# A change to a kernel

A Trainium2 kernel in raw Bass. Each change is traced through the code before it is run; then its result is given, and at the end why.

## The inputs

From the reference program:

~~~python
kernel_name = 'mk_hybrid_d1_jaxref_r4_2c368b'
~~~

The reference program's inputs, by name, type and shape:

~~~text
L0_attn_a_x: float32 [1, 2048, 512]
L0_attn_a_Wq: float32 [512, 512]
L0_attn_a_Wk: float32 [512, 512]
L0_attn_a_Wv: float32 [512, 512]
L0_attn_a_Wo: float32 [512, 512]
L0_attn_b_Wq: float32 [512, 2048]
L0_attn_b_Wk: float32 [512, 2048]
L0_attn_b_Wv: float32 [512, 2048]
L0_attn_b_conv_q_w: float32 [2048, 4]
L0_attn_b_conv_q_b: float32 [2048]
L0_attn_b_conv_k_w: float32 [2048, 4]
L0_attn_b_conv_k_b: float32 [2048]
L0_attn_b_conv_v_w: float32 [2048, 4]
L0_attn_b_conv_v_b: float32 [2048]
L0_attn_b_Wfa: float32 [512, 128]
L0_attn_b_Wfb: float32 [128, 2048]
L0_attn_b_A_log: float32 [16]
L0_attn_b_dt_bias: float32 [2048]
L0_attn_b_Wb: float32 [512, 16]
L0_attn_b_Wga: float32 [512, 128]
L0_attn_b_Wgb: float32 [128, 2048]
L0_attn_b_o_norm_w: float32 [128]
L0_attn_b_Wo: float32 [2048, 512]
L0_ffn_Wg: float32 [512, 8]
L0_ffn_bg: float32 [8]
L0_ffn_Wgate: float32 [6, 512, 256]
L0_ffn_bgate: float32 [6, 256]
L0_ffn_Wup: float32 [6, 512, 256]
L0_ffn_bup: float32 [6, 256]
L0_ffn_Wdown: float32 [6, 256, 512]
L0_ffn_bdown: float32 [6, 512]
L0_ffn_Ws_up: float32 [512, 512]
L0_ffn_bs_up: float32 [512]
L0_ffn_Ws_down: float32 [512, 512]
L0_ffn_bs_down: float32 [512]
~~~

## The kernel

This version passes the check below. Parts that the changes do not touch are left out, as marked.

~~~python
from contextlib import ExitStack, contextmanager
import concourse.bass as bass
from concourse import mybir
F32 = mybir.dt.float32
I32 = mybir.dt.int32
ALU = mybir.AluOpType
ACT = mybir.ActivationFunctionType
AX = mybir.AxisListType
P = 128
T = 2048
D = 512
NT = T // P
KC = D // P
EPS = 1e-5
NR = 6
NE = 8
FH = 256
HC = FH // P
SC = D // P
FT = 512
FN = T // FT
H = 16
HJ = 4
HE = 2
HU = HJ * HE
HG = H // HU
C = 32
TT = 256
TN = T // TT
RB = TT // P
HALO = 3
CH = TT // C
NG = HE * CH
HB = C // 2
LEVELS = 5
KEPS = 1e-6
UNITS = TN * HG
SLOTS = CH
PROJ = 3 * HU
RING = 6
JOB_BANKS = (4, 5, 6, 7)
K_ID, K_ONE, K_JM, K_MASK, K_EPS5, K_EPS6, K_JLT = 0, 128, 256, 260, 452, 453, 454
K_N = 518
D_EYE, D_ROW, D_M0 = 0, 256, 512
D_N = 514
# ... lines 46 to 67 left out
def delta_constants():
    import numpy as np
    c = np.zeros((P, D_N), np.float32)
    p = np.arange(P)
    c[:, D_EYE:D_EYE + HB * HB] = np.eye(HB, dtype=np.float32).reshape(-1)
    for m in range(8):
        c[:, D_ROW + m * C + m] = 1.0
    c[:, D_M0] = p % C < HB
    c[:, D_M0 + 1] = p % C >= HB
    return c
class Order:
    def __init__(self, eng, sem, base=0):
        self.eng, self.sem, self.base, self.n = eng, sem, base, 0
    def done(self, ins):
        ins.then_inc(self.sem, 1)
        self.n += 1
        return self.n
    def wait(self, n=None):
        self.eng.wait_ge(self.sem, self.base + (self.n if n is None else n))
@contextmanager
def stage_semaphores(nc):
    used = []
    def sem(name):
        used.append(nc.alloc_semaphore(name=name))
        return used[-1]
    yield sem
    nc.clear_and_free_semaphores(used)
    nc.all_engine_barrier()
def norm_stage(nc, tag, x_sb, xnt, ps, cst, gram=False, source=None, constants_from=None, ahead=None, store_to=None):
    with ExitStack() as c2:
        sem = c2.enter_context(stage_semaphores(nc))
        sb = lambda n, s: c2.enter_context(nc.sbuf_tensor(tag + n, s, F32))
# ... lines 100 to 103 left out
        xn = sb("xn", [P, 2, D])
        order = sem(tag + "dve_order")
        var_ready = sem(tag + "var_ready")
        std_ready = sem(tag + "std_ready")
# ... lines 108 to 113 left out
        with nc.Block() as block:
# ... lines 115 to 131 left out
            def _(dve):
                o = Order(dve, order)
                for i in range(NT):
                    if source is not None and i % 4 == 0:
# ... lines 136 to 156 left out
            def _(act):
                if constants_from is not None:
                    act.wait_ge(const_in, 16)
                act.wait_ge(var_ready, 1)
                act.activation(rstd[:, :], mv[:, :, 1], ACT.Sqrt, bias=cst[:, K_EPS5:K_EPS5 + 1]).then_inc(std_ready, 1)
                with act.Fori(0, NT // 2, 1) as ii:
                    for b in range(2):
                        i = ii * 2 + b
                        act.wait_ge(xn_read[b], ii + 1)
                        act.activation(xnt[:, :, bass.ds(i * P, P)],
                                       ps[:, b, :].rearrange("p (k t) -> p k t", k=KC), ACT.Copy).then_inc(bank_free[b], 1)
# ... lines 168 to 187 left out
def attention_stage(nc, x_sb, xnt, ps, cst, dram, ahead):
    with ExitStack() as c2:
        sem = c2.enter_context(stage_semaphores(nc))
        sb = lambda n, s: c2.enter_context(nc.sbuf_tensor("at_" + n, s, F32))
# ... lines 192 to 194 left out
        w_in = {n: sem("at_in_" + n) for n in w}
        g_upper, g_turned, g_ready, t1_ps, t1_ready, s_ps, neg_max, exp_ready, p_ready, r1_ps, r1_ready, m_ps, m_ready, order = (
            sem("at_" + n) for n in ("g_upper", "g_turned", "g_ready", "t1_ps", "t1_ready", "s_ps", "neg_max", "exp_ready", "p_ready",
                                     "r1_ps", "r1_ready", "m_ps", "m_ready", "order"))
        y_ps = [sem(f"at_y_ps{b}") for b in range(4)]
        y_read = [sem(f"at_y_read{b}") for b in range(4)]
        with nc.Block() as block:
            @block.sync
            def _(sp):
                for n in ("wk", "wq", "wo", "wvt"):
                    sp.dma_start(w[n][:, :, :], dram[n].rearrange("(k p) n -> p k n", p=P)).then_inc(w_in[n], 16)
                ahead(sp)
            @block.tensor
            def _(pe):
                def product(banks, lhs, rhs, signal):
                    for e in range(KC):
                        for k in range(KC):
                            last = pe.matmul(ps[:, banks + e, :], lhs[:, k, e * P:(e + 1) * P], rhs[:, k, :],
                                             start=(k == 0), stop=(k == KC - 1))
                        last.then_inc(signal, 1)
# ... lines 215 to 262 left out
            def _(dve):
                o = Order(dve, order)
                for e in range(KC):
                    dve.wait_ge(s_ps, e + 1)
# ... lines 267 to 278 left out
def ffn_stage(nc, tag, x_sb, xnt, ps, cst, dram, store_to, wg, wu, wgu_in):
    with ExitStack() as c2:
        sem = c2.enter_context(stage_semaphores(nc))
        sb = lambda n, s: c2.enter_context(nc.sbuf_tensor(tag + n, s, F32))
# ... lines 283 to 301 left out
        cmp_a, cmp_b = (wb[:, 0, 2 * n:2 * n + 2, :].rearrange("p a (b c d) -> p (a b) c d", c=NE, d=NE) for n in range(2))
        names = ("w_in", "wr_in", "wd_in", "wsu_in", "wsd_in", "wt_out", "order", "logits_ps", "logits_max",
                 "exp_ready", "probs_ready", "wt_ps", "wt_ready", "acc_ps", "acc_read", "stored", "gated")
        (w_in, wr_in, wd_in, wsu_in, wsd_in, wt_out, order, logits_ps, logits_max, exp_ready, probs_ready, wt_ps,
         wt_ready, acc_ps, acc_read, stored, gated) = (sem(tag + n) for n in names)
        up_ps, gate_ready, hid_ready, hid_read = ([sem(tag + f"{n}{b}") for b in range(2)]
# ... lines 308 to 310 left out
        NU = len(units)
        ALL = FN * NU
        routed = lambda v: NR * HC * (v // NU) + max(v % NU - SC, 0)
        wt_dram = nc.dram_tensor(tag + "weights_by_expert", [NT, NE, P], F32).ap()
        x_dram = store_to.rearrange("(n p) d -> n p d", p=P)
        with nc.Block() as block:
# ... lines 317 to 328 left out
                def spread(s):
                    if s >= 2:
                        for b in range(2):
                            sp.wait_ge(hid_ready[b], (s - 1) * NU // 2)
                    for n in range(NR):
                        sp.dma_start(wb[:, s % 2, n, :].rearrange("p (i t) -> p i t", t=P),
                                     wt_dram[4 * s:4 * s + 4, n, :].unsqueeze(0).broadcast_to([P, 4, P])).then_inc(wb_in[s % 2][n], 16)
# ... lines 336 to 426 left out
            def _(dve):
                o = Order(dve, order)
                step = lambda ins: (o.done(ins), o.wait())
                dve.wait_ge(wr_in, 32)
# ... lines 431 to 448 left out
                step(dve.reciprocal(sm[:, :], sm[:, :]))
                step(dve.tensor_tensor(pw[:, :, :], pw[:, :, :], sm[:, :].unsqueeze(2).broadcast_to([P, NT, NE]),
                                       ALU.mult))
                dve.memset(pw[:, :, NR:NR + 1], 1.0).then_inc(probs_ready, 1)
                dve.wait_ge(wt_ps, 1)
                dve.tensor_copy(wtp[:, :], ps[:, 3, 0:P]).then_inc(wt_ready, 1)
                for v in range(ALL):
                    s, (n, c) = v // NU, units[v % NU]
                    b = v % 2
                    if n < NR:
                        dve.wait_ge(up_ps[b], v // 2 + 1)
                        dve.wait_ge(gate_ready[b], (routed(v) - b) // 2 + 1)
                        dve.scalar_tensor_tensor(act_g[:, b, :], ps[:, 2 * b + 1, :], bu[:, n * HC + c:n * HC + c + 1],
                                                 act_g[:, b, :], ALU.add, ALU.mult).then_inc(gated, 1)
                        if c == 0:
                            dve.wait_ge(wb_in[s % 2][n], 16 * (s // 2 + 1))
                        dve.wait_ge(gated, routed(v) + 1)
                        dve.wait_ge(hid_read[b], v // 2)
                        dve.tensor_tensor(hid[:, b, :], act_g[:, b, :], wb[:, s % 2, n, :], ALU.mult).then_inc(hid_ready[b], 1)
                    if v % NU == 0 and s > 0 or v == ALL - 1:
                        e = s - 1 if v < ALL - 1 else s
                        for i in range(4):
                            dve.wait_ge(acc_ps, 4 * e + i + 1)
                            dve.tensor_tensor(x_sb[:, e * 4 + i, :], ps[:, 4 + i, :], x_sb[:, e * 4 + i, :],
                                              ALU.add).then_inc(acc_read, 1)
def main_jobs(k, sl):
    if sl in (3, 4):
        jobs = [("rows", k - 1, i, q) for q in (2 * sl - 6, 2 * sl - 5) for i in range(RB)]
    else:
        unit, first = {0: (k + 1, 8), 1: (k + 1, 12), 2: (k + 1, 16), 5: (k + 1, 20), 6: (k + 2, 0), 7: (k + 2, 4)}[sl]
        jobs = [("proj", unit, first + n, 0) for n in range(4)]
    return [(j[:3], j[3]) for j in jobs if 0 <= j[1] < UNITS]
def short_jobs(k, sl, at):
    w, w2, p = k + 1, k + 2, k - 1
    table = {(0, "long"): [("vrow", k, 1)], (0, "inner"): [("vrow", k, 2)], (0, "split"): [("vrow", k, 3)],
             (1, "inner"): [("gate", p, 0), ("gate", p, 1)], (1, "split"): [("gate", p, 2)], (1, "end"): [("gate", p, 3)],
             (2, "long"): [("turn", p, 0), ("turn", p, 1)], (2, "inner"): [("turn", p, 2)], (2, "split"): [("turn", p, 3)],
             (3, "states"): [("level", w, 0)], (3, "long"): [("level", w, 1)], (3, "end"): [("level", w, 2)],
             (4, "states"): [("sums", w, 0)], (4, "long"): [("level", w, 3)], (4, "end"): [("level", w, 4)],
             (5, "long"): [("level", w, 5)],
             (6, "long"): [("krow", w, 0), ("dec", w2, 0)], (6, "inner"): [("krow", w, 1), ("dec", w2, 1)],
             (6, "split"): [("dec", w2, 2)], (6, "end"): [("dec", w2, 3)],
             (7, "states"): [("cross", w, 0)], (7, "long"): [("krow", w, 2)], (7, "inner"): [("krow", w, 3), ("corner", w, 0)],
             (7, "end"): [("vrow", w, 0)]}
    once = {(1, "end"): ("beta", w, 0), (3, "split"): ("ga", w, 0), (4, "split"): ("fa", w2, 0)}.get((sl, at))
    jobs = [once] if once and once[1] % HG == 0 else []
    return [j for j in jobs + table.get((sl, at), []) if 0 <= j[1] < UNITS]
def place_jobs():
    order = []
    for k in range(-2, UNITS + 1):
        for sl in range(SLOTS):
            main = [j for j, _ in main_jobs(k, sl)]
            order += short_jobs(k, sl, "states") + main[0:2] + short_jobs(k, sl, "long") + short_jobs(k, sl, "inner")
            order += main[2:3] + short_jobs(k, sl, "split") + main[3:4] + short_jobs(k, sl, "end")
    last = {job: n for n, job in enumerate(order)}
    ends, used, place = {b: -1 for b in JOB_BANKS}, {b: 0 for b in JOB_BANKS}, {}
    for job in order:
        if job not in place:
            bank = min(JOB_BANKS, key=lambda b: ends[b])
            place[job] = (bank, used[bank])
            used[bank] += 1
            ends[bank] = last[job]
    return place
def delta_stage(nc, x_in, x_out, xnt_dram, ps, cst, d):
    with ExitStack() as c2:
        sem = c2.enter_context(stage_semaphores(nc))
        sb = lambda n, s: c2.enter_context(nc.sbuf_tensor("dl_" + n, s, F32))
        dcs = sb("dconst", [P, D_N])
        xt = sb("xt", [P, 2, KC, HALO + TT])
        xr = sb("xr", [P, RB, D])
        wab = sb("wab", [P, KC, 2 * P + H])
        wfb = sb("wfb", [P, HU * P])
        wgb = sb("wgb", [P, HU * P])
        wo = sb("wo", [P, 2, 2, D])
        wq = sb("wqkv", [P, RING, KC, P])
        par = sb("par", [P, H, 17])
        nega = sb("nega", [P, H])
        onw = sb("onw", [P, 1])
        qkv = sb("qkv", [P, 3, NG, HJ, C])
        dec = sb("dec", [P, NG, HJ, C])
        kq2 = sb("kq", [P, 2, 2, NG, HJ, C])
        kkt2 = sb("kkt", [P, 2, NG, P])
        val2 = sb("val", [P, 2, NG, P])
        amat2 = sb("amat", [P, 2, NG, 2, C])
        zd2 = sb("zd", [P, 2, NG, C])
        state = sb("state", [P, H, P])
        alt = sb("alt", [P, HU, P])
        sdec = sb("sdec", [P, HJ, HE, P])
        tot2 = sb("tot", [P, 2, NG, HJ])
        fa = sb("fa", [P, TT])
# ... lines 539 to 555 left out
        KK, QQ, VV = 0, 1, 2
# ... lines 557 to 577 left out
        KPS, UPS, OPS = 0, 1, 2
# ... lines 579 to 582 left out
        b_dram = nc.dram_tensor("betas", [H, TT], F32).ap()
        names = """const_ready wab_in par_in onw_in dc_in kps r_ready u_ps u_ready s_ps s_read sd_ready o_ps o_read o_squared tapped
            q_silu k_silu v_silu k_square q_square softplus_abs softplus_exp softplus_ln series near_ready softplus_sum decay_ready
            decayed late left early_keys tot_ready roots kap_ready blocks_ready solved halves z_ready ofac_var ofac_std ofac_ready
            scaled beta_out beta_in xt_in wfb_in wgb_in wo_read x_loaded x_stored nega_ready act_order dve_order
            pool_order""".split()
        s = {n: sem("dl_" + n) for n in names}
        full = {b: sem(f"dl_full{b}") for b in JOB_BANKS}
# ... lines 591 to 593 left out
        def wait_full(eng, *job):
            bank, n = place[job]
            eng.wait_ge(full[bank], n + 1)
        def wait_read(eng, *job):
            bank, n = place[job]
            eng.wait_ge(read[bank], n + 1)
        with nc.Block() as block:
            @block.sync
            def _(sp):
                def load_proj(n):
                    u, i = n // PROJ, n % PROJ
                    if n >= RING:
                        wait_full(sp, "proj", (n - RING) // PROJ, (n - RING) % PROJ)
                    sp.dma_start(wq[:, n % RING], d["dw_qkv"][u % HG, i]).then_inc(w_in[n % RING], 16)
                def load_wo(n):
                    if n >= 4 * UNITS:
                        return
                    u, q = (n - 2) // 4, (n - 2) % 4
                    if n >= 2 and q == 3:
                        wait_full(sp, "rows", u, RB - 1)
                    elif n >= 2:
                        sp.wait_ge(s["wo_read"], 3 * u + q + 1)
                    sp.dma_start(wo[:, n % 2], d["dwo"][n % (4 * HG)]).then_inc(wo_in[n % 2], 16)
# ... lines 617 to 630 left out
                for k in range(-2, UNITS + 1):
                    w, w2, p = k + 1, k + 2, k - 1
                    for sl in range(SLOTS):
                        for job, q in main_jobs(k, sl):
# ... lines 635 to 658 left out
                        if sl == 6 and 0 <= p < UNITS and p % HG == HG - 1:
# ... lines 660 to 663 left out
                            if p < UNITS - 1:
                                sp.wait_ge(s["x_stored"], 16 * (i + 1))
                                sp.dma_start(xr[:], x_in[i + 1]).then_inc(s["x_loaded"], 16)
                        if sl == 7 and 0 <= w2 < UNITS - 1:
                            wait_full(sp, "dec", w2, 3)
                            sp.dma_start(wfb[:], d["dwfb"][(w2 + 1) % HG]).then_inc(s["wfb_in"], 16)
                sp.wait_ge(s["x_stored"], 16 * TN)
            @block.gpsimd
            def _(pool):
# ... lines 673 to 678 left out
                def series(u):
                    pool.wait_ge(s["softplus_exp"], u + 1)
                    if u > 0:
                        pool.wait_ge(s["softplus_sum"], u)
                    for n, c in enumerate((1.0 / 3.0, -0.5, 1.0)):
                        if n == 0:
                            pool.tensor_scalar(poly[:, :], all_w, -0.25, c, ALU.mult, ALU.add).then_inc(s["series"], 1)
                        else:
                            pool.wait_ge(s["series"], 6 * u + 2 * n)
                            pool.tensor_scalar(poly[:, :], poly[:, :], c, None, ALU.add).then_inc(s["series"], 1)
                        pool.wait_ge(s["series"], 6 * u + 2 * n + 1)
                        pool.tensor_tensor(poly[:, :], poly[:, :], all_w, ALU.mult).then_inc(s["series"], 1)
                def near_zero(u):
                    if u >= 2:
                        pool.wait_ge(s["o_ps"], SLOTS * (u - 1))
                    pool.tensor_scalar(flat(kq(u)[:, 1]), all_w, 2.0 ** -6, None, ALU.is_lt).then_inc(s["near_ready"], 1)
                def o_scale(u):
                    pool.wait_ge(s["ofac_ready"], u + 1)
                    for n in range(4):
                        gs = slice(CH * (n % HE) + 4 * (n // HE), CH * (n % HE) + 4 * (n // HE) + 4)
                        pool.tensor_tensor(val(u)[:, gs, :], val(u)[:, gs, :], ofac[:, gs].unsqueeze(2).broadcast_to([P, 4, P]),
                                           ALU.mult).then_inc(s["scaled"], 1)
                def decayed(u, a):
                    pool.wait_ge(s["q_silu" if a == QQ else "k_silu"], u + 1)
                    pool.wait_ge(s["decay_ready"], u + 1)
                    pool.tensor_tensor(flat(kq(u)[:, a]), flat(qkv[:, a]), flat(dec[:]), ALU.mult).then_inc(s["decayed"], 1)
# ... lines 705 to 732 left out
                for k in range(-2, UNITS + 1):
                    w, w2, p = k + 1, k + 2, k - 1
                    prep, ahead, post = 0 <= w < UNITS, 0 <= w2 < UNITS, 0 <= p < UNITS
                    if prep:
                        near_zero(w)
# ... lines 738 to 745 left out
                    if ahead:
                        series(w2)
            @block.scalar
            def _(act):
# ... lines 750 to 757 left out
                def decay_state(k, sl):
                    n = SLOTS * k + sl
                    if sl == 0:
                        act.wait_ge(s["tot_ready"], k + 1)
                    if n > 0:
                        act.wait_ge(s["s_read"], n)
                    for e in range(HE):
                        for j in range(HJ):
                            last = act.activation(sdec[:, j, e, :], heads_state(k, sl)[:, HJ * e + j, :], ACT.Copy,
                                                  scale=tot(k)[:, CH * e + sl, j:j + 1])
                    last.then_inc(s["sd_ready"], 1)
                def take_o(u, sl):
                    n = SLOTS * u + sl
                    act.wait_ge(s["o_ps"], n + 1)
                    act.activation(by_half(val(u))[:, :, sl, :], ps[:, OPS, both].rearrange("p (e v) -> p e v", e=HE),
                                   ACT.Copy).then_inc(s["o_read"], 1)
                    act.wait_ge(s["o_read"], n + 1)
                    for e in range(HE):
                        if n >= 1:
                            act.wait_ge(s["o_squared"], HE * (n - 1) + e + 1)
                        act.activation(junk[:, e, :], val(u)[:, CH * e + sl, :], ACT.Square,
                                       accum_out=oss(u)[:, CH * e + sl:CH * e + sl + 1]).then_inc(s["o_squared"], 1)
                def take_u(k, sl):
                    act.wait_ge(s["u_ps"], SLOTS * k + sl + 1)
                    act.activation(ubuf[:, sl % 2], ps[:, UPS, both].rearrange("p (e v) -> p e v", e=HE),
                                   ACT.Copy).then_inc(s["u_ready"], 1)
# ... lines 784 to 799 left out
                def silu(u, a, signal):
                    for n in range(HU):
                        wait_read(act, "proj", u, HU * (1, 0, 2)[a] + n)
                    act.activation(flat(qkv[:, a]), flat(qkv[:, a]), ACT.Silu).then_inc(signal, 1)
                def rows_out(dst, *job):
                    bank = bank_of(*job)
                    wait_full(act, *job)
                    act.activation(by_half(dst)[:, :, 2 * job[2]:2 * job[2] + 2, :],
                                   ps[:, bank, :].rearrange("p (e c v) -> p e c v", e=HE, v=P), ACT.Copy).then_inc(read[bank], 1)
# ... lines 809 to 852 left out
                def inverse_norms(u):
                    f = kap(u).rearrange("p w g -> p (w g)")
                    wait_read(act, "sums", u, 0)
                    act.preload_act_table_set("natural_log_exp_and_others")
                    o.done(act.activation(kap(u).rearrange("p w g -> p g w"), by_block(turned)[:, :, 0:2], ACT.Ln, bias=eps6))
                    o.wait()
                    act.activation(f, f, ACT.Exp, scale=-0.5).then_inc(s["roots"], 1)
                def shorts(k, sl, at):
                    for job in short_jobs(k, sl, at):
                        if job[0] not in ("level", "turn", "sums", "cross", "corner"):
                            short(job)
                def taps(jobs):
                    for job, _ in jobs:
                        if job[0] == "proj":
                            tap(*job[1:])
                for k in range(-2, UNITS + 1):
                    w, w2, p = k + 1, k + 2, k - 1
                    run, prep, ahead, post = 0 <= k < UNITS, 0 <= w < UNITS, 0 <= w2 < UNITS, 0 <= p < UNITS
                    for sl in range(SLOTS):
                        main = main_jobs(k, sl)
                        if run:
                            decay_state(k, sl)
                        if sl == 0 and post:
                            take_o(p, SLOTS - 1)
                        elif sl > 0 and run:
                            take_o(k, sl - 1)
                        if sl == 3 and prep:
                            act.wait_ge(s["k_silu"], w + 1)
                            act.activation(kkt(w).rearrange("p g v -> p (g v)"), flat(qkv[:, KK]),
                                           ACT.Square).then_inc(s["k_square"], 1)
                        if sl == 7 and ahead:
                            for n in range(4):
                                wait_read(act, "dec", w2, n)
                            if post:
                                for i in range(RB):
                                    wait_full(act, "rows", p, i)
                            act.activation(all_w, flat(dec[:]), ACT.Abs).then_inc(s["softplus_abs"], 1)
                        taps(main[0:1])
                        shorts(k, sl, "states")
                        taps(main[1:2])
                        shorts(k, sl, "long")
                        if run:
                            take_u(k, sl)
                        if sl == 0 and prep:
                            act.wait_ge(s["softplus_exp"], w + 1)
                            if w >= 2:
                                act.wait_ge(s["kps"], SLOTS * (w - 1))
                            act.activation(flat(kq(w)[:, 0]), all_w, ACT.Ln, bias=one).then_inc(s["softplus_ln"], 1)
                            silu(w, QQ, s["q_silu"])
                        if sl == 2 and prep:
                            act.wait_ge(s["softplus_sum"], w + 1)
                            act.preload_act_table_set("natural_log_exp_and_others")
                            for n in range(HU):
                                h = head(w, n)
                                last = act.activation(one_head(dec, n), one_head(dec, n), ACT.Exp, scale=nega[:, h:h + 1])
                            last.then_inc(s["decay_ready"], 1)
                        if sl == 3 and prep:
                            act.wait_ge(s["q_silu"], w + 1)
                            if post:
                                wait_full(act, "turn", p, 3)
                            act.activation(val(w).rearrange("p g v -> p (g v)"), flat(qkv[:, QQ]),
                                           ACT.Square).then_inc(s["q_square"], 1)
                        if sl == 4 and prep:
                            inverse_norms(w)
                        if sl == 6 and prep:
                            silu(w, VV, s["v_silu"])
                        if sl == 7 and ahead:
                            act.wait_ge(s["softplus_abs"], w2 + 1)
                            act.preload_act_table_set("natural_log_exp_and_others")
                            act.activation(all_w, all_w, ACT.Exp, scale=-1.0).then_inc(s["softplus_exp"], 1)
                        shorts(k, sl, "inner")
                        taps(main[2:3])
                        shorts(k, sl, "split")
                        if sl == 2 and prep:
                            silu(w, KK, s["k_silu"])
                        taps(main[3:4])
                        shorts(k, sl, "end")
                        if sl == 1 and post:
                            act.wait_ge(s["ofac_var"], p + 1)
                            act.preload_act_table_set("natural_log_exp_and_others")
                            o.done(act.activation(ofac[:, :], ofac[:, :], ACT.Ln, bias=eps5))
                            o.wait()
                            act.activation(ofac[:, :], ofac[:, :], ACT.Exp, scale=-0.5).then_inc(s["ofac_std"], 1)
            @block.vector
            def _(dve):
                o = Order(dve, s["dve_order"])
                step = lambda ins: (o.done(ins), o.wait())
                dve.wait_ge(s["const_ready"], 1)
                dve.wait_ge(s["dc_in"], 16)
                dve.wait_ge(s["par_in"], 16)
                dve.wait_ge(s["onw_in"], 16)
                def residual(k, sl):
                    if sl % 2 == 0:
                        wait_read(dve, "vrow", k, sl // 2)
                    dve.wait_ge(s["kps"], SLOTS * k + sl + 1)
                    for e in range(HE):
                        g = CH * e + sl
                        last = dve.scalar_tensor_tensor(rbuf[:, e, :], ps[:, KPS, mid(e)], nkap(k)[:, g:g + 1], val(k)[:, g, :],
                                                        ALU.mult, ALU.add)
                    last.then_inc(s["r_ready"], 1)
                def add_state(k, sl):
                    n = SLOTS * k + sl
                    dve.wait_ge(s["sd_ready"], n + 1)
                    dve.wait_ge(s["s_ps"], n + 1)
                    dve.tensor_tensor(heads_state(k, sl + 1).rearrange("p (e j) v -> p j e v", e=HE), sdec[:, :, :, :],
                                      ps[:, 0:HJ, 0:HE * P].rearrange("p j (e v) -> p j e v", e=HE),
                                      ALU.add).then_inc(s["s_read"], 1)
                def convolve(u, i):
                    a, n = (QQ, KK, VV)[i // HU], i % HU
                    h, bank = head(u, n), bank_of("proj", u, i)
                    y_ = one_head(qkv[:, a], n)
                    tap_ = lambda dl: dve.scalar_tensor_tensor(y_, chunks(ps[:, bank, HALO - dl:HALO - dl + TT]),
                                                               par[:, h, 4 * a + 3 - dl:4 * a + 4 - dl], y_, ALU.mult, ALU.add)
                    dve.wait_ge(s["tapped"], PROJ * u + i + 1)
                    step(tap_(1))
                    step(tap_(2))
                    tap_(3).then_inc(read[bank], 1)
                def choose(u):
                    ln, mask = flat(kq(u)[:, 0]), flat(kq(u)[:, 1])
                    dve.wait_ge(s["near_ready"], u + 1)
                    dve.wait_ge(s["series"], 6 * u + 6)
                    dve.wait_ge(s["softplus_ln"], u + 1)
                    dve.tensor_copy(waited[:, 0:1], cst[:, K_ONE:K_ONE + 1])
                    step(dve.copy_predicated(ln, mask.bitcast(I32), poly[:, :]))
                    dve.scalar_tensor_tensor(flat(dec[:]), flat(dec[:]), 0.0, flat(kq(u)[:, 0]),
                                             ALU.max, ALU.add).then_inc(s["softplus_sum"], 1)
                def late_tokens(u, lv):
                    m = 1 << (lv - 1)
                    nb = HU * TT // (2 * m)
                    dv = flat(dec[:]).rearrange("p (n r m) -> p n r m", r=2, m=m)
                    late = kq(u).rearrange("p a g j t -> p a (g j t)").rearrange("p a (n r m) -> p a n r m", r=2, m=m)[:, :, :, 1, :]
                    wait_full(dve, "level", u, lv)
                    if lv > 1:
                        dve.wait_ge(s["left"], LEVELS * u + lv - 1)
                    dve.tensor_tensor(late, late, dv[:, :, 0, 0:1].unsqueeze(1).broadcast_to([P, 2, nb, m]),
                                      ALU.mult).then_inc(s["late"], 1)
                    dve.wait_ge(s["late"], LEVELS * u + lv)
                    dve.tensor_tensor(dv[:, :, 0, 0:1], dv[:, :, 0, 0:1], dv[:, :, 1, 0:1], ALU.mult).then_inc(s["left"], 1)
# ... lines 991 to 1007 left out
                def whole_decay(u):
                    dve.wait_ge(s["left"], LEVELS * (u + 1))
                    dve.tensor_copy(tot(u), dec[:, :, :, 0]).then_inc(s["tot_ready"], 1)
                def turn_beta(u):
                    dve.wait_ge(s["beta_in"], 16 * HU * (u // HG + 1))
                    o.done(dve.transpose(bt, bbt[:, u % HG, :]))
                    mark[("bt", u)] = o.n
                def norm_rows(u):
                    bank = bank_of("sums", u, 0)
                    wait_full(dve, "sums", u, 0)
                    dve.transpose(turned[:].rearrange("p g t -> p (g t)"), ps[:, bank, :]).then_inc(read[bank], 1)
                def norm_tables(u):
                    kapk = kap(u)[:, 0, :]
                    o.wait(mark[("bt", u)])
                    dve.wait_ge(s["roots"], u + 1)
                    o.done(dve.tensor_tensor(kb1, kapk, bt[:, 0:NG], ALU.mult))
                    dve.tensor_scalar(nkap(u), kapk, -1.0, None, ALU.mult).then_inc(s["kap_ready"], 1)
                    o.wait()
                    step(dve.tensor_tensor(kbd.rearrange("p (r g) -> p r g", r=2), kb1.unsqueeze(1).broadcast_to([P, 2, NG]),
                                           kapk.unsqueeze(1).broadcast_to([P, 2, NG]), ALU.mult))
                    step(dve.transpose(kbt, kbd))
                    step(dve.tensor_scalar(kbs[:, 0:HB], kbt[:, 0:HB], m0, None, ALU.mult))
                    step(dve.scalar_tensor_tensor(kbs[:, 0:HB], kbt[:, HB:C], m1, kbs[:, 0:HB], ALU.mult, ALU.add))
                def blocks_out(u):
                    wait_read(dve, "level", u, LEVELS)
                    x1 = turned[:].rearrange("p g t -> p (g t)").rearrange("p (t c) -> p t c", c=C)
                    step(dve.transpose(turned[:].rearrange("p g t -> p (g t)"),
                                       amat(u)[:, :, 0, :].rearrange("p g (h t) -> p t h g", h=2)))
                    step(dve.tensor_scalar(nd, x1[:, :, 0:HB], m0, None, ALU.mult))
                    step(dve.scalar_tensor_tensor(nd, x1[:, :, HB:C], m1, nd, ALU.mult, ALU.add))
                    step(dve.tensor_tensor(nd, nd, kbs[:, 0:HB].unsqueeze(2).broadcast_to([P, HB, HB]), ALU.mult))
                    dve.tensor_tensor(y, eye, nd, ALU.subtract).then_inc(s["blocks_ready"], 1)
                def blocks_in(u):
                    yx = turned[:].rearrange("p g t -> p (g t)").rearrange("p (t c) -> p t c", c=C)
                    dve.wait_ge(s["solved"], u + 1)
                    o.done(dve.tensor_scalar(yx[:, :, 0:HB], y, m0, None, ALU.mult))
                    step(dve.tensor_scalar(yx[:, :, HB:C], y, m1, None, ALU.mult))
                    step(dve.transpose(zd(u).rearrange("p g (h t) -> p t h g", h=2),
                                       turned[:].rearrange("p g t -> p (g t)")))
                    dve.transpose(turned[:].rearrange("p g t -> p (g t)"),
                                  zd(u).rearrange("p g t -> p (g t)")).then_inc(s["halves"], 1)
                def cross_out(u):
                    bank = bank_of("cross", u, 0)
                    wait_full(dve, "cross", u, 0)
                    dve.tensor_tensor(xcr[:, :, 0:HB], ps[:, bank, 0:NG * HB].rearrange("p (g t) -> p g t", t=HB),
                                      kbd[:, 0:NG].unsqueeze(2).broadcast_to([P, NG, HB]), ALU.mult).then_inc(read[bank], 1)
                def corner_in(u):
                    bank = bank_of("corner", u, 0)
                    wait_full(dve, "corner", u, 0)
                    dve.tensor_tensor(zd(u)[:, :, HB:C], zd(u)[:, :, HB:C],
                                      ps[:, bank, 0:NG * HB].rearrange("p (g t) -> p g t", t=HB),
                                      ALU.subtract).then_inc(read[bank], 1)
                    wait_read(dve, "corner", u, 0)
                    dve.tensor_tensor(zd(u), zd(u), kb1.unsqueeze(2).broadcast_to([P, NG, C]),
                                      ALU.mult).then_inc(s["z_ready"], 1)
                def o_var(u):
                    kapq = kap(u)[:, 1, :]
                    dve.wait_ge(s["o_squared"], HE * SLOTS * (u + 1))
                    step(dve.tensor_tensor(ofac[:, :], oss(u), kapq, ALU.mult))
                    dve.scalar_tensor_tensor(ofac[:, :], ofac[:, :], 1.0 / (P * P), kapq, ALU.mult,
                                             ALU.mult).then_inc(s["ofac_var"], 1)
                def o_factor(u):
                    dve.wait_ge(s["ofac_std"], u + 1)
                    dve.scalar_tensor_tensor(ofac[:, :], ofac[:, :], float(P) ** -0.5, kap(u)[:, 1, :],
                                             ALU.mult, ALU.mult).then_inc(s["ofac_ready"], 1)
                def gated(u, n):
                    bank = bank_of("turn", u, n)
                    if n == 0:
                        for j in range(4):
                            wait_read(dve, "gate", u, j)
                    wait_full(dve, "turn", u, n)
                    o_ = sg[:, HJ * (n % HE):HJ * (n % HE) + HJ, P * (n // HE):P * (n // HE) + P]
                    dve.scalar_tensor_tensor(o_, ps[:, bank, :].rearrange("p (j t) -> p j t", j=HJ), onw[:, 0:1], o_,
                                             ALU.mult, ALU.mult).then_inc(read[bank], 1)
                def add_rows(u, n):
                    bank = bank_of("rows", u, n)
                    if n == 0 and u % HG == 0:
                        dve.wait_ge(s["x_loaded"], 16 * (u // HG + 1))
                    if u % HG > 0:
                        wait_read(dve, "rows", u - 1, n)
                    wait_full(dve, "rows", u, n)
                    dve.tensor_tensor(xr[:, n, :], ps[:, bank, :], xr[:, n, :], ALU.add).then_inc(read[bank], 1)
                mark = {}
                for k in range(-2, UNITS + 1):
                    w, w2, p = k + 1, k + 2, k - 1
                    run, prep, ahead, post = 0 <= k < UNITS, 0 <= w < UNITS, 0 <= w2 < UNITS, 0 <= p < UNITS
                    done_before = {0: [(w, 7), (w, 8), (w, 9)], 1: [(w, 11), (w, 12), (w, 13)], 2: [(w, 15), (w, 16), (w, 17)],
                                   3: [(w, 19)], 4: [], 5: [(w, 20)], 6: [(w, 22), (w, 23), (w2, 0), (w2, 1)],
                                   7: [(w2, 3), (w2, 4), (w2, 5)]}
                    done_behind = {0: [(w, 10)], 1: [(w, 14)], 2: [(w, 18)], 3: [], 4: [], 5: [(w, 21)], 6: [(w2, 2)], 7: [(w2, 6)]}
                    def convolutions(table, sl):
                        for u, i in table[sl]:
                            if 0 <= u < UNITS:
                                convolve(u, i)
                    for sl in range(SLOTS):
                        if run:
                            residual(k, sl)
                        if sl == 2 and post:
                            o_factor(p)
                        if sl == 3 and post:
                            gated(p, 2)
                            gated(p, 3)
                        if sl == 3 and prep:
                            level_take(w, 0)
                        if sl == 4 and prep:
                            late_tokens(w, 2)
                            level_take(w, 2)
                            norm_rows(w)
                        if sl == 5 and post:
                            for n in range(RB):
                                add_rows(p, n)
                        if sl == 5 and prep:
                            late_tokens(w, 4)
                            level_take(w, 4)
                        if sl == 7 and prep:
                            cross_out(w)
                        convolutions(done_before, sl)
                        if sl in (3, 4, 5) and prep:
                            late_tokens(w, 2 * sl - 5)
                        if run:
                            add_state(k, sl)
                        if sl == 5 and prep:
                            whole_decay(w)
                        if sl in (3, 4, 5) and prep:
                            level_take(w, 2 * sl - 5)
                        if sl == 1 and prep:
# ... lines 1134 to 1137 left out
                        if sl == 5 and prep:
                            blocks_out(w)
                        convolutions(done_behind, sl)
                        if sl == 2 and post:
                            gated(p, 0)
# ... lines 1143 to 1150 left out
            def _(pe):
                def keys_state(k, sl):
                    n = SLOTS * k + sl
                    if n > 0:
                        pe.wait_ge(s["s_read"], n)
                    for e in range(HE):
                        for j in range(HJ):
                            last = pe.matmul(ps[part(j), KPS, mid(e)], kq(k)[:, 0, CH * e + sl, j, :],
                                             heads_state(k, sl)[:, HJ * e + j, :], start=True, stop=True)
                    last.then_inc(s["kps"], 1)
                def output_state(u, sl):
                    n = SLOTS * u + sl
                    if n > 0:
                        pe.wait_ge(s["o_read"], n)
                    pe.wait_ge(s["s_read"], n + 1)
                    for e in range(HE):
                        for j in range(HJ):
                            pe.matmul(ps[part(j), OPS, mid(e)], kq(u)[:, 1, CH * e + sl, j, :], heads_state(u, sl)[:, HJ * e + j, :],
                                      start=(e == 0), stop=False, skip_group_check=True)
                def output_inner(u, sl):
                    pe.wait_ge(s["u_ready"], SLOTS * u + sl + 1)
                    for e in range(HE):
                        for j in range(HJ):
                            last = pe.matmul(ps[part(j), OPS, mid(e)], amat(u)[part(j), CH * e + sl, 1, :],
                                             ubuf[part(j), sl % 2, e, :], start=False, stop=True, skip_group_check=True)
                    last.then_inc(s["o_ps"], 1)
                def solve_u(k, sl):
                    n = SLOTS * k + sl
                    if sl == 0:
                        pe.wait_ge(s["z_ready"], k + 1)
                    pe.wait_ge(s["r_ready"], n + 1)
                    for e in range(HE):
                        for j in range(HJ):
                            last = pe.matmul(ps[part(j), UPS, mid(e)], zd(k)[part(j), CH * e + sl, :], rbuf[part(j), e, :],
                                             start=True, stop=True)
                    last.then_inc(s["u_ps"], 1)
                def state_step(k, sl):
                    n = SLOTS * k + sl
                    if sl % 2 == 0:
                        wait_read(pe, "krow", k, sl // 2)
                    if n > 0:
                        pe.wait_ge(s["o_read"], n)
                    pe.wait_ge(s["u_ready"], n + 1)
                    for e in range(HE):
                        for j in range(HJ):
                            last = pe.matmul(ps[:, j, P * e:P * e + P], kkt(k)[part(j), CH * e + sl, :], ubuf[part(j), sl % 2, e, :],
                                             start=True, stop=True)
                    last.then_inc(s["s_ps"], 1)
                def claim(job):
                    bank, n = place[job]
                    if n > 0:
                        pe.wait_ge(read[bank], n)
                    return bank
                def main_job(job, q):
# ... lines 1205 to 1214 left out
                    else:
                        if q == 0:
                            for e in range(HE):
                                wait_read(pe, "turn", u, HE * i + e)
                        if i == 0:
                            pe.wait_ge(wo_in[q % 2], 16 * (2 * u + q // 2 + 1))
# ... lines 1221 to 1227 left out
                def by_rows(bank, src, n):
                    for m in range(4):
                        g = CH * (m // 2) + 2 * n + m % 2
                        last = pe.transpose(ps[:, bank, P * m:P * m + P], src[:, g].rearrange("p j t -> p (j t)"), ident)
                    return last
                def heads_pair(bank, weights, n, rhs):
                    for i in range(2):
                        last = pe.matmul(ps[:, bank, TT * i:TT * i + TT], weights[:, P * (2 * n + i):P * (2 * n + i) + P], rhs,
                                         start=True, stop=True)
                    return last
                def short_job(job):
# ... lines 1239 to 1256 left out
                    elif kind in ("fa", "ga", "beta"):
# ... lines 1258 to 1260 left out
                        for m in range(KC):
                            last = pe.matmul(ps[0:c1 - c0, bank, 0:TT], wab[:, m, c0:c1], xt[:, u // HG % 2, m, HALO:],
                                             start=(m == 0), stop=(m == KC - 1))
                    elif kind == "turn":
                        pe.wait_ge(s["scaled"], 4 * u + n + 1)
                        by_chunk = ps[:, bank, :].rearrange("p (j c t) -> p c j t", j=HJ, t=C)
# ... lines 1267 to 1292 left out
                                last = pe.matmul(ps[part(j), bank, C * g:C * g + C], qkv[:, KK, g, j, :], qkv[:, QQ, g, j, :],
                                                 start=True, stop=True)
                    else:
                        m = 1 << (n - 1)
                        if n == 1:
                            pe.wait_ge(s["decayed"], 2 * u + 2)
                        else:
                            pe.wait_ge(s["late"], LEVELS * u + n - 1)
                            pe.wait_ge(s["early_keys"], LEVELS * u + n - 1)
                        for g in range(NG):
                            for j in range(HJ):
                                rhs = kq(u)[:, :, g, j, :].rearrange("p w (e r m) -> p w e r m", r=2, m=m)[:, :, :, 1, :]
                                last = pe.matmul(ps[part(j), bank, C * g:C * g + C], qkv[:, KK, g, j, :], rhs,
                                                 start=True, stop=True)
                    last.then_inc(full[bank], 1)
                def all_short(k, sl, at):
                    for job in short_jobs(k, sl, at):
                        short_job(job)
                def all_main(jobs):
                    for job, q in jobs:
                        main_job(job, q)
                pe.wait_ge(s["const_ready"], 1)
                pe.wait_ge(s["dc_in"], 16)
                for k in range(-2, UNITS + 1):
                    run = 0 <= k < UNITS
                    for sl in range(SLOTS):
                        main = main_jobs(k, sl)
                        previous = (k - 1, SLOTS - 1) if sl == 0 else (k, sl - 1)
                        put_out = 0 <= previous[0] < UNITS
                        if run:
                            keys_state(k, sl)
                        if put_out:
                            output_state(*previous)
                        all_short(k, sl, "states")
                        if put_out:
                            output_inner(*previous)
                        all_main(main[0:2])
                        all_short(k, sl, "long")
                        if run:
                            solve_u(k, sl)
                        all_short(k, sl, "inner")
                        all_main(main[2:3])
                        if run:
                            state_step(k, sl)
                        all_short(k, sl, "split")
                        all_main(main[3:4])
                        all_short(k, sl, "end")
def program(nc, d, out, until=9):
    with ExitStack() as ctx:
        sem = lambda n: ctx.enter_context(nc.semaphore(n))
        ps = ctx.enter_context(nc.psum_tensor("psum", [P, 8, 512], F32))
        cst = ctx.enter_context(nc.sbuf_tensor("constants_sb", [P, K_N], F32))
        x1 = nc.dram_tensor("x_after_attention", [T, D], F32).ap()
        x2 = nc.dram_tensor("x_after_experts", [T, D], F32).ap()
        x3 = nc.dram_tensor("x_after_delta", [T, D], F32).ap()
        xnt_dram = nc.dram_tensor("xn_transposed", [P, KC, T], F32).ap()
        def gates_weights(c2, n):
            wg = c2.enter_context(nc.sbuf_tensor(f"wgate{n}", [P, NR, KC, FH], F32))
            wu = c2.enter_context(nc.sbuf_tensor(f"wup{n}", [P, NR, KC, FH], F32))
            wgu_in = sem(f"wgu_in{n}")
            def ahead(sp):
                sp.dma_start(wg[:], d["wgate"]).then_inc(wgu_in, 16)
                sp.dma_start(wu[:], d["wup"]).then_inc(wgu_in, 16)
            return wg, wu, wgu_in, ahead
        with ExitStack() as c2:
            x_sb = c2.enter_context(nc.sbuf_tensor("x1_sb", [P, NT, D], F32))
            xnt = c2.enter_context(nc.sbuf_tensor("xnt1_sb", [P, KC, T], F32))
            wg, wu, wgu_in, ahead = gates_weights(c2, 1)
            norm_stage(nc, "n1_", x_sb, xnt, ps, cst, gram=True, source=d["x"], constants_from=d["constants"])
            attention_stage(nc, x_sb, xnt, ps, cst, d, ahead)
            norm_stage(nc, "n2_", x_sb, xnt, ps, cst)
            ffn_stage(nc, "f1_", x_sb, xnt, ps, cst, d, x2 if until > 1 else out, wg, wu, wgu_in)
            if until == 1:
                return
            norm_stage(nc, "n3_", x_sb, xnt, ps, cst, store_to=xnt_dram)
        by_tile = lambda x: x.rearrange("(m n p) d -> m p n d", n=RB, p=P)
        delta_stage(nc, by_tile(x2), by_tile(x3 if until > 2 else out), xnt_dram, ps, cst, d)
        if until == 2:
            return
        with ExitStack() as c2:
            x_sb = c2.enter_context(nc.sbuf_tensor("x3_sb", [P, NT, D], F32))
            xnt = c2.enter_context(nc.sbuf_tensor("xnt3_sb", [P, KC, T], F32))
# ... lines 1375 to 1377 left out
def arrange(inputs):
    import numpy as np
    f = {k.split("L0_")[1]: np.asarray(v) for k, v in inputs.items()}
    rows = lambda a, k: a.reshape(k, P, -1).transpose(1, 0, 2)
    d = {"constants": constants(), "x": f["attn_a_x"][0]}
# ... lines 1383 to 1408 left out
def kernel(**inputs):
    import numpy as np
    import concourse.bacc as bacc
    from concourse.bass_utils import run_bass_kernel_spmd
    arrays = arrange(inputs)
    nc = bacc.Bacc("TRN2", target_bir_lowering=False, num_devices=1)
    d = {n: nc.dram_tensor("in_" + n, a.shape, mybir.dt.from_np(a.dtype), kind="ExternalInput").ap()
         for n, a in arrays.items()}
    out = nc.dram_tensor("out", (T, D), F32, kind="ExternalOutput").ap()
    program(nc, d, out)
    r = run_bass_kernel_spmd(nc, [{"in_" + n: a for n, a in arrays.items()}], core_ids=[0])
    return r.results[0]["out"].reshape(1, T, D)
~~~

## The check

Each version is built for the chip and then run in the instruction-level simulator with its race detector on. The run must end, and the outputs must be finite and agree with the reference within bounds. A version can fail by a data race, a semaphore race, a deadlock, NaN or inf, wrong values, a read of memory that it has not written, or a refusal by the build. The simulator fills memory that was never written with NaN and refuses most reads of bytes that still belong to an earlier tile.

## Change 1, to the kernel above

~~~diff
--- before.py
+++ after.py
@@ -482,7 +482,7 @@
     w, w2, p = k + 1, k + 2, k - 1
     table = {(0, "long"): [("vrow", k, 1)], (0, "inner"): [("vrow", k, 2)], (0, "split"): [("vrow", k, 3)],
              (1, "inner"): [("gate", p, 0), ("gate", p, 1)], (1, "split"): [("gate", p, 2)], (1, "end"): [("gate", p, 3)],
-             (2, "long"): [("turn", p, 0), ("turn", p, 1)], (2, "inner"): [("turn", p, 2)], (2, "split"): [("turn", p, 3)],
+             (2, "inner"): [("turn", p, 0), ("turn", p, 1)], (2, "split"): [("turn", p, 2)], (2, "end"): [("turn", p, 3)],
              (3, "states"): [("level", w, 0)], (3, "long"): [("level", w, 1)], (3, "end"): [("level", w, 2)],
              (4, "states"): [("sums", w, 0)], (4, "long"): [("level", w, 3)], (4, "end"): [("level", w, 4)],
              (5, "long"): [("level", w, 5)],
@@ -498,8 +498,8 @@
     for k in range(-2, UNITS + 1):
         for sl in range(SLOTS):
             main = [j for j, _ in main_jobs(k, sl)]
-            order += short_jobs(k, sl, "states") + main[0:2] + short_jobs(k, sl, "long") + short_jobs(k, sl, "inner")
-            order += main[2:3] + short_jobs(k, sl, "split") + main[3:4] + short_jobs(k, sl, "end")
+            order += short_jobs(k, sl, "states") + main[0:1] + short_jobs(k, sl, "long") + short_jobs(k, sl, "inner")
+            order += main[1:3] + short_jobs(k, sl, "split") + main[3:4] + short_jobs(k, sl, "end")
     last = {job: n for n, job in enumerate(order)}
     ends, used, place = {b: -1 for b in JOB_BANKS}, {b: 0 for b in JOB_BANKS}, {}
     for job in order:
@@ -889,7 +889,6 @@
                             act.activation(all_w, flat(dec[:]), ACT.Abs).then_inc(s["softplus_abs"], 1)
                         taps(main[0:1])
                         shorts(k, sl, "states")
-                        taps(main[1:2])
                         shorts(k, sl, "long")
                         if run:
                             take_u(k, sl)
@@ -921,7 +920,7 @@
                             act.preload_act_table_set("natural_log_exp_and_others")
                             act.activation(all_w, all_w, ACT.Exp, scale=-1.0).then_inc(s["softplus_exp"], 1)
                         shorts(k, sl, "inner")
-                        taps(main[2:3])
+                        taps(main[1:3])
                         shorts(k, sl, "split")
                         if sl == 2 and prep:
                             silu(w, KK, s["k_silu"])
@@ -1326,12 +1325,12 @@
                         all_short(k, sl, "states")
                         if put_out:
                             output_inner(*previous)
-                        all_main(main[0:2])
+                        all_main(main[0:1])
                         all_short(k, sl, "long")
                         if run:
                             solve_u(k, sl)
                         all_short(k, sl, "inner")
-                        all_main(main[2:3])
+                        all_main(main[1:3])
                         if run:
                             state_step(k, sl)
                         all_short(k, sl, "split")
~~~

### Trace

**Step 1. Hunks.**
- `short_jobs`: slot 2's turn jobs move. 0 and 1 go from "long" to "inner", 2 from "inner" to "split", 3 from "split" to "end".
- `place_jobs`: `main[1]` now comes after the "long" and "inner" shorts. This renumbers `place`, so `full[bank]`/`read[bank]` targets shift for PSUM banks 4 to 7.
- Scalar, first hunk: `taps(main[1:2])` is removed ahead of "long".
- Scalar, second hunk: `taps(main[1:3])` follows "inner".
- Tensor: `all_main(main[0:1])` before "long", `all_main(main[1:3])` after "inner", still ahead of `state_step`.
No shape, tile, buffer or semaphore is added.

**Step 2. Do the three orders agree?** PE issues states, main 0, long, `solve_u`, inner, main 1 and 2, `state_step`, split, main 3, end. `place_jobs` lists exactly that. ACT uses the same order for its own jobs. `full[bank]` is raised only by PE, in issue order, and the Trainium skill's TensorE page says matmuls complete in program order. So `wait_full` values match the new numbering. The printed consumers compute bank and count from `place`.

**Step 3. Two readers, one `read` semaphore.** ACT and DVE both increment `read[bank]`. Could increments for tenants n and n+1 swap? `claim` does `pe.wait_ge(read[bank], n)` before tenant n writes, and its reader waits for its full signal or, for a convolution, `tapped`. The increments form a chain, so that question closes. The body of `main_job` is partly unseen, but the order is the same for both sides.

**Step 4. Bank rule.** For single-use jobs `min(... ends[b])` takes the oldest bank, so a job reuses the bank of the job four before it. The danger is PE claiming before `state_step` a bank whose reader stands behind `add_state` on DVE, which waits `s_ps`.

**Step 5. Slot 2, middle k.** Order without beta: 14, g2, 15, g3, 16, t0, t1, 17, 18, t2, 19, t3.
- 16 takes 14's bank, t0 takes g2's, t1 takes 15's, 17 takes g3's, 18 takes 16's.
- DVE runs residual, `o_factor(p)`, then convolutions 15, 16, 17 before `add_state`. Every needed read lies before it or on ACT.
- After `state_step`: t2 takes t0's bank. DVE reaches `gated(p, 0)` after `add_state` and convolution 18. Tap 18 is in `taps(main[1:3])`, ahead of split. It can proceed.
- 19 takes t1's bank, needing `gated(p, 1)`. Its call is in left-out lines. The old order 16, 17, t0, t1, t2, 18, t3, 19 also gave 19 the bank of t1, so the dependency is identical.
- t3 takes 17's bank, already read before `add_state`.
With beta, 16 takes g2's bank, t0 15's, t1 g3's, 17 beta's, and 18 still 16's. Convolution 15 needs only a tap from slot 1.

**Step 6. Late turns against slot 3.** DVE runs `residual(k, 3)` before `gated(p, 2)`. Does t3 or an earlier slot 2 job need `gated(p, 2)`? No: t2 needs gated 0, 19 needs gated 1, t3 needs convolution 17. `keys_state(k, 3)` follows on PE. Then L0 takes 18's bank, rows 0 takes t2's, L1 takes 19's and rows 1 takes t3's. DVE does gated 2, gated 3, `level_take(w, 0)`, convolution 19, all before `add_state`. Rows 1 now waits after `solve_u`, but its `wait_read` on turns 2 and 3 is met earlier.

**Step 7. Slots 3 and 4, rows held.** The list is rows0 q0, rows1 q0, rows0 q1, rows1 q1, then q2 and q3; relative order is unchanged. L2, sums, L3, L4 circulate in the other two banks, plus ga or fa. L3 takes L2's bank, read in slot 4 ahead of `add_state`. L4 takes L3's bank when fa exists, at "end", after `level_take(w, 3)` can run.

**Step 8. Slot 5.** Order 20, L5, 21, 22, `state_step`, 23. Without fa, 20 takes L3's bank, L5 rows 0's, 21 rows 1's, 22 L4's, 23 takes 20's. With fa, 20 takes rows 0's and L5 fa's. `add_rows` and `level_take(w, 4)` precede convolutions. Convolution 20 waits tap 20, still main 0; 21 stands behind `add_state`.

**Step 9. Slot 6.** Order 0, kr0, dec0, kr1, dec1, 1, 2, `state_step`, dec2, 3, dec3. Predecessors: L5, 21, 22, 23, 0, kr0, dec0, kr1, dec1, 1.
Is there a loop between `silu(w, VV)` and tap 1? ACT waits there for convolution 23, which DVE does before (w2, 1). Then kr1 and dec1 are read, and tap 1 follows; dec1 needs only convolution (w2, 0), tapped earlier. It closes.

**Step 10. Slot 7.** Order cross, 4, kr2, kr3, corner, 5, 6, `state_step`, 7, vrow0. Predecessors: 2, dec2, 3, dec3, cross, 4, kr2, kr3, corner. Corner needs `cross_out`, ahead of the convolutions. Vrow0 now needs `corner_in`; its call is left out. Even at the very end of DVE's slot it would need only `state_step`, convolution 6 and the corner product, all issued before vrow0. A place in the next slot 0 cannot be excluded by printed text, though argument w points to this iteration.

**Step 11. Slots 0 and 1.** Order 8, vr1, vr2, 9, 10, vr3, 11; predecessors 5, 6, 7, vr0, 8, vr1, vr2. Convolution 7 precedes 8 and 9 and also frees `silu(w, QQ)`. Slot 1 without beta: 12, g0, g1, 13, 14, g2, 15, g3, on 9, 10, vr3, 11, 12, g0, g1, 13. Convolution 13 needs a tap ahead of `state_step`, which the new order gives.

**Step 12. Edges.** At k = -2 and -1 no gate, turn or rows exists. In k = -1, 16 to 19 take 13, 14, 15 and beta's banks; 15 is read first in slot 2. At k = UNITS there is no `state_step` or `add_state` to form a loop.

**Step 13. SBUF hazards of later turns.** Turn reads `val(p)`, which shares parity with `val(w)`. The overwrite in slot 3 does `wait_full(act, "turn", p, 3)`. `ofac` reuse stays behind turn through `scaled` and `gated`. `sg` writes precede rows by `wait_read(pe, "turn", ...)`. Later tap writes to `qkv` only gain ordering from PE. The weight ring keeps main-job order; the unseen SP lines are not judged.

**Step 14. Forecast.** No cycle or unordered access appears. The riskiest change is vrow0 on corner's bank, then t2 on t0's. The latter is closed by `gated(p, 0)` following an `add_state` whose `state_step` was issued before "split". A hang through an unseen call site is the remaining risk. A pass is expected.

Verdict before the run: it passes the check (chance of passing: 87 in 100).

### Result

The version passed the check. It also gave the right result on a Trainium2 chip.

## Why change 1 passed

A near version deadlocked:

~~~text
DeadlockException: Deadlock detected!
simulate(): machine quiescent with 25 timeline(s) still parked — deadlock:
  core 0 I-10882: parked on SemWait { wait: SyncWait { sync_type: semaphore, id: 110, ant_name: Some("dl_s_ps"), wait_mode: sem_ge_imm, wait_value: Some(7), wait_reg: None }, receive_overhead_ns: 7 }
  core 0 I-17071: parked on SemWait { wait: SyncWait { sync_type: semaphore, id: 161, ant_name: Some("dl_read5"), wait_mode: sem_ge_imm, wait_value: Some(22), wait_reg: None }, receive_overhead_ns: 29 }
[cut]
~~~

From that version to this one (the hunks that bear on the fault; 3 others are left out):

~~~diff
--- before.py
+++ after.py
@@ -499,6 +499,6 @@
         for sl in range(SLOTS):
             main = [j for j, _ in main_jobs(k, sl)]
-            order += short_jobs(k, sl, "states") + main[0:2] + short_jobs(k, sl, "long") + short_jobs(k, sl, "inner")
-            order += main[2:3] + short_jobs(k, sl, "split") + main[3:4] + short_jobs(k, sl, "end")
+            order += short_jobs(k, sl, "states") + main[0:1] + short_jobs(k, sl, "long") + short_jobs(k, sl, "inner")
+            order += main[1:3] + short_jobs(k, sl, "split") + main[3:4] + short_jobs(k, sl, "end")
     last = {job: n for n, job in enumerate(order)}
     ends, used, place = {b: -1 for b in JOB_BANKS}, {b: 0 for b in JOB_BANKS}, {}
@@ -1092,8 +1091,8 @@
                     w, w2, p = k + 1, k + 2, k - 1
                     run, prep, ahead, post = 0 <= k < UNITS, 0 <= w < UNITS, 0 <= w2 < UNITS, 0 <= p < UNITS
-                    done_before = {0: [(w, 7), (w, 8)], 1: [(w, 11), (w, 12)], 2: [(w, 15), (w, 16)], 3: [(w, 19)], 4: [], 5: [(w, 20)],
-                                   6: [(w, 22), (w, 23), (w2, 0)], 7: [(w2, 3), (w2, 4)]}
-                    done_behind = {0: [(w, 9), (w, 10)], 1: [(w, 13), (w, 14)], 2: [(w, 17), (w, 18)], 3: [], 4: [], 5: [(w, 21)],
-                                   6: [(w2, 1), (w2, 2)], 7: [(w2, 5), (w2, 6)]}
+                    done_before = {0: [(w, 7), (w, 8), (w, 9)], 1: [(w, 11), (w, 12), (w, 13)], 2: [(w, 15), (w, 16), (w, 17)],
+                                   3: [(w, 19)], 4: [], 5: [(w, 20)], 6: [(w, 22), (w, 23), (w2, 0), (w2, 1)],
+                                   7: [(w2, 3), (w2, 4), (w2, 5)]}
+                    done_behind = {0: [(w, 10)], 1: [(w, 14)], 2: [(w, 18)], 3: [], 4: [], 5: [(w, 21)], 6: [(w2, 2)], 7: [(w2, 6)]}
                     def convolutions(table, sl):
                         for u, i in table[sl]:
@@ -1327,10 +1326,10 @@
                         if put_out:
                             output_inner(*previous)
-                        all_main(main[0:2])
+                        all_main(main[0:1])
                         all_short(k, sl, "long")
                         if run:
                             solve_u(k, sl)
                         all_short(k, sl, "inner")
-                        all_main(main[2:3])
+                        all_main(main[1:3])
                         if run:
                             state_step(k, sl)
~~~

The risky place is a bank claim issued before `state_step` whose reader stands behind `add_state`; that is a cycle through `s_ps`. The rule comes from the code: `claim` waits on `read[bank]`, `add_state` waits on `s_ps`, and both queues run in order.

The near version parked on `dl_s_ps` ≥ 7, which is `SLOTS * 0 + 6 + 1`: `add_state(0, 6)`. Its slot 6 order was 0, 1, krow 0, dec 0, krow 1, dec 1, 2, then `state_step`. Dec 1 takes the bank of projection 1. Its convolution, `(w2, 1)`, stood in `done_behind`, after `add_state`. The message does not name the job of the `dl_read5` ≥ 22 wait, but the count does. In the near version's `place_jobs` order 89 jobs precede dec 1 of unit 2, all single-use, so the four banks rotate evenly. Since 89 = 4 · 22 + 1, dec 1 is tenant 22 of bank 5, and its `claim` waits for `read[5]` ≥ 22.

Here two things remove the cycle. `done_before[6]` holds `(w2, 1)`, as the kernel before the change already did. In addition, with `main[0:1]` before "long" and `main[1:3]` after "inner", dec 1 takes projection 0's bank, also convolved before `add_state`. Convolution 1 now waits for a product issued after "inner", but `all_main(main[1:3])` still precedes `state_step` on PE, and none of the printed waits ahead of the matching taps on ACT needs this slot's `state_step`. So `s_ps` is reached.

The trace in hindsight. The forecast was right. Step 4 states the deciding pattern, and step 9 applies it to slot 6: dec 1 needs only projection 0, and 1 still precedes `state_step`.

One step is false. Step 5, with beta: "t1 g3's, 17 beta's". `jobs = [once] if ...` puts beta ahead of gate 3, so turn 1 takes beta's bank and 17 takes gate 3's. Both claims still have readers that do not depend on this slot's `add_state`.

Steps 5 and 10 left the calls of `gated(p, 1)` and `corner_in` open; step 3 leaned on the partly printed `main_job`. The pass settles, in the simulator, that none of them closes a cycle. The chip result was correct too.

To carry over. When jobs sharing rotating banks are reordered, work out each claim's previous tenant again, and check that its reader does not stand behind a wait for something the claiming engine issues only later.
